# A change to a kernel

A Trainium2 kernel in raw Bass. Each change is traced through the code before it is run; then its result is given, and at the end why.

## The inputs

From the reference program:

~~~python
kernel_name = 'mk_gps_d1_gnn_r8_c06a70'
~~~

The reference program's inputs, by name, type and shape:

~~~text
x: float32 [6250, 512]
src: int32 [100000]
dst: int32 [100000]
L0_gnn_W_src: float32 [512, 512]
L0_gnn_b_src: float32 [512]
L0_gnn_W_dst: float32 [512, 512]
L0_gnn_b_dst: float32 [512]
L0_gnn_W_val: float32 [512, 512]
L0_gnn_b_val: float32 [512]
L0_gnn_attn_l: float32 [8, 64]
L0_gnn_attn_r: float32 [8, 64]
L0_mix_W_qkv: float32 [512, 1536]
L0_mix_random_matrix: float32 [64, 32]
L0_mix_W_out: float32 [512, 512]
L0_mix_b_out: float32 [512]
L0_ffn_Wr: float32 [512, 8]
L0_ffn_W1: float32 [8, 512, 256]
L0_ffn_W2: float32 [8, 256, 512]
~~~

## The kernel

This version passes the check below. Parts that the changes do not touch are left out, as marked.

~~~python
from contextlib import ExitStack
import numpy as np
import concourse.bass as bass
from concourse import mybir
F32 = mybir.dt.float32
F32R = mybir.dt.float32r
I32 = mybir.dt.int32
U16 = mybir.dt.uint16
BF16 = mybir.dt.bfloat16
ALU = mybir.AluOpType
ACT = mybir.ActivationFunctionType
AX = mybir.AxisListType
ENGINE = mybir.EngineType
P = 128
N, D, E = 6250, 512, 100000
H, HF = 8, 64
HD = 32
X, XF = 8, 256
KC = D // P
NT = -(-N // P)
NP = NT * P
U = 16
ET = -(-E // (P * U)) * U
EP = ET * P
ST = ET + NT - 1
NCH = ST // U
KB = -(-ET // P)
TB = -(-ST // P)
HS = ST // 2
BIG = 1.0e30
ROUND = 1.5 * 2.0 ** 23
NEG_SLOPE = 0.2
LN_EPS = 1e-5
V = 4
DH = D + H
SETUP_DMAS, WEIGHT_DMAS, EXPERT_DMAS = 9, 7, 7
RG = 7
NG = NT // RG
TOP = 2
CAP = NP
XT = (TOP * NP - X) // P + X
SPARE = 8
# ... lines 43 to 48 stand in the diff
    "acc_shut", "bk_mm", "blr_set", "c_half", "c_out", "chunk_in0", "chunk_in1", "dlt", "dst_out",
    "dummy_set", "e_gelu", "e_hhi", "e_hmm", "e_ht", "e_htp", "e_lin", "e_out", "e_sub", "e_tp", "e_xhi",
    "e_xt", "e_ymm", "ends_in", "ends_out", "er_mm", "er_split", "ev_tp", "experts_in", "fac_in", "fl_mm",
    "fold_mm", "fold_out", "fold_v", "g_in", "g_mm", "g_out", "g_zero", "hot_t", "jn_den", "jn_m", "jn_x",
    "lg_mm", "lg_tp", "lg_xt", "lk_done", "lk_mm", "local_out", "m_in", "m_tp", "mx_b", "mx_mm", "mx_n1",
    "mx_n2", "mx_norm", "mx_out", "mx_q0", "mx_q1", "mx_q2", "mx_q3", "mx_qn", "mx_st0", "mx_st1", "mx_st2",
    "mx_st3", "p_exp", "p_row", "p_set", "pj_kexp", "pj_kf", "pj_kmin", "pj_ks", "pj_kv", "pj_q", "pj_qf",
    "pj_st0", "pj_st1", "pj_tp", "pj_tt", "pj_v", "pj_vout", "pj_x0", "pj_x1", "pj_x2", "pj_x3", "pj_xhi",
    "pj_xn", "pj_xt", "prep_link", "pw_hi", "pw_lo", "qf_st0", "qf_st1", "r_exp", "r_sum", "r_zeroed",
    "rb_mm", "rescaled", "rows_in0", "rows_in1", "rt_exp", "rt_link", "rt_mask", "rt_pos", "rt_rank",
    "rt_sub", "sc_mm", "sc_out", "sel_in", "sel_mm", "setup_in", "st_agg", "st_eps", "st_inv", "st_seen",
    "start_mm", "step_idx", "step_mm", "step_pv", "tab_begun", "tab_cols", "tab_mm", "tab_rows", "tables_in",
    "tabs_ready", "tabs_ready2", "tok_put", "v_set", "w_hi", "w_lo", "weights_in", "wo_in", "xn_st0",
    "xn_st1", "xn_st2", "xn_st3", "y_slots")
def quarter(j, n=NT, u=4):
    return 16 * ((n - 1 - j) // u + 1)
def chained(first, count, *users):
    done, table = count, {}
    for name, n in users:
        table[name] = (first, done)
        done += n
    return table
REUSED = {
# ... lines 72 to 77 left out
    **chained("rows_in0", 16 * U * NCH // 2, ("cy_in0", 0)),
    **chained("rows_in1", 16 * U * NCH // 2, ("cy_in1", 0)),
# ... lines 80 to 82 left out
    **chained("tables_in", 32, ("tok_cleared", 16), ("ey_st3", 0)),
    **chained("mx_n1", NT, ("act_step", ST)),
    **chained("p_row", 3, ("tok_zero", 1)),
    **chained("st_seen", NT, ("jn_bn", NT)),
    **chained("st_agg", NT, ("jn_ag", NT)),
    **chained("st_eps", NT, ("jn_eps", NT)),
    **chained("st_inv", NT, ("jn_inv", NT)),
    **chained("pj_xn", NT, ("jn_xn", NT)),
}
def turns(eng, body, n=NT, u=2, peeled=1, left=0):
    for t in range(u * peeled):
        body(t, t % u, t // u)
    with eng.Fori(peeled, n // u - left) as i:
        for j in range(u):
# ... lines 97 to 110 stand in the diff
def room_of(eng, d):
    return eng.snap((d & 1) * (2 * D), min_val=0, max_val=2 * D)
def next_tile(eng, d, turn):
    return eng.snap((d + turn).with_bounds(min_val=0, max_val=NT - 1))
def wait_past(eng, sem, t, lag):
    if not isinstance(t, int) or t >= lag:
        eng.wait_ge(sem, t + (1 - lag))
def not_last(t, n=NT):
    return not (isinstance(t, int) and t == n - 1)
def later(t, lag):
    return not isinstance(t, int) or t >= lag
def gps_layer(nc, x, src_rows, dst_rows, dst_last, w_src, b_src, w_dst, b_dst, w_val, b_val, attn_l,
              attn_r, w_qk_t, w_v, r_mat, w_out, b_out, w_r, w_1, w_2, out):
    v_table = nc.dram_tensor("v_table", (NP, DH), F32, kind="Internal").ap()
# ... lines 125 to 133 left out
    def rows(dram, t):
        return dram[bass.ds(t * P, P), :]
    with ExitStack() as ctx:
# ... lines 137 to 141 left out
        col_no = sb("col_no", [P, P])
# ... lines 143 to 158 left out
        chunk_conn = sb("chunk_conn", [H, NCH])
        chunk_dst = sb("chunk_dst", [H, NCH])
# ... lines 161 to 164 left out
        r_all = sb("r_all", [P, H])
# ... lines 166 to 170 left out
        diag = sb("diag", [H, H])
        hot_first = sb("hot_first", [H, P])
        ARENA = 45400
        with nc.sbuf_tensor("arena", [P, ARENA], F32) as arena:
# ... lines 175 to 196 left out
        def at(off, *shape, dt=None):
            n = int(np.prod(shape))
            assert off + n <= ARENA, (off, shape)
            v = arena[:, off:off + n]
            if dt is not None:
                v = v.bitcast(dt)
            if len(shape) == 2:
                v = v.rearrange("p (a b) -> p a b", a=shape[0])
            elif len(shape) == 3:
                v = v.rearrange("p (a b c) -> p a b c", a=shape[0], b=shape[1])
            return v
# ... lines 208 to 226 left out
        first_tab = at(o, NCH // 2 + 1, dt=U16); o += NCH // 2 + 1
        turn_tab = at(o, NCH // 2 + 1, dt=U16); o += NCH // 2 + 1
# ... lines 229 to 258 left out
        s_wqt = at(o, 8, D); o += 8 * D
        s_al = at(o, D); o += D
        s_ar = at(o, D); o += D
        s_bs = at(o, D); o += D
        s_bd = at(o, D); o += D
        assert o <= 26448, o
        o = b_end
        g_mat = at(o, 2, D); o += 2 * D
        ks_diag = at(o, 2, P); o += 2 * P
        qf = at(o, 4, 2, P); o += 8 * P
        xm = at(o, 4, D); o += 4 * D
        norm = [at(o + i * 2 * P, 2 * P) for i in range(2)]; o += 4 * P
        qn = [at(o + i * 2 * P, 2, P) for i in range(2)]; o += 4 * P
# ... lines 272 to 278 stand in the diff
        pen = at(o, 2, P + 1); o += 2 * (P + 1)
        assert o <= 26448, o
        o = b_end
        e_buf = at(o, U, H); o += U * H
        t_fwd = at(o, P); o += P
        t_full = at(o, P); o += P
        m_t = at(o, P); o += P
        acc_kept = at(o, 2, HALF); o += DH
        e_flat = e_buf.rearrange("p s h -> p (s h)")
        e_halves = e_buf.rearrange("p s (i h) -> p s i h", i=2)
        wr = at(wr_at, KC, X)
        w1 = at(w1_at, KC, X * XF)
        w2 = at(w2_at, 2, X * D)
# ... lines 292 to 316 left out
        first = sb("first", [P, 2, RG])
# ... lines 318 to 320 left out
        gates = sb("gates", [P, NT, TOP])
        slot_of = sb("slot_of", [P, NT, TOP], I32)
        e_tiles = sb("e_tiles", [P, X])
        e_cum = sb("e_cum", [P, X])
        e_past = sb("e_past", [P, X])
        e_cols = sb("e_cols", [P, 6])
        x_tab = sb("x_tab", [1, P], U16)
        row_tab = sb("row_tab", [1, P], U16)
        e_idx = sb("e_idx", [P, 8], I32)
        e_start = sb("e_start", [P, X - 1])
        e_shift = sb("e_shift", [P, X - 1])
        er_flat = er_parts.rearrange("p t i h -> p (t i h)")
        er_all_flat = er_all.rearrange("p t h -> p (t h)")
# ... lines 334 to 340 stand in the diff
            if name not in sems:
                sems[name] = sem(name)
            return sems[name]
        for name in SEMAPHORES:
            s(name)
        block = ctx.enter_context(nc.Block())
        def apart(eng, sem_, value):
            if not isinstance(value, int):
                value = eng.to_reg(value)
                eng.wait_ge(s("p_set"), 1)
            eng.wait_ge(sem_, value)
        def past(name, value):
            return s(name), value + REUSED.get(name, (name, 0))[1]
        def by_chunk(w):
            return w.rearrange("(c p) n -> p c n", p=P)
        def bcast(row_ap):
            return row_ap.broadcast_to([P, row_ap.shape[-1]])
# ... lines 358 to 361 left out
        def looked_up(engine, table, t, n, top):
            return nc.values_load_multi_w_load_instructions(
                table[0:1, bass.ds(t, n)], engines=(engine,), min_val=0, max_val=top,
                skip_runtime_bounds_check_because="the tables count edge tiles and node tiles, whatever dst holds")[1]
        def chunk_places(engine, c, n):
            return list(zip(looked_up(engine, first_tab, c, n, NT - 1), looked_up(engine, turn_tab, c, n, 2 ** U - 1)))
        @block.sync
        def _(sp):
            for dst, src in ((dst_f.bitcast(I32), dst_rows.rearrange("(b p) e -> p b e", p=P)),
                             (src_f.bitcast(I32), src_rows.rearrange("(b p) e -> p b e", p=P)),
                             (s_last[0:NT - 1, :].bitcast(I32), dst_last.broadcast_to([NT - 1, ET])),
# ... lines 373 to 375 left out
            def proj(t, j, r):
                wait_past(sp, s("pj_kv"), t, 4)
                sp.dma_start(xs[:, j, :], rows(x, t)).then_inc(s(f"pj_x{j}"), 16)
                if later(t, 3):
                    v_store(t - 3, (j - 3) % 2)
                if later(t, 4):
# ... lines 382 to 403 left out
            def mix(t, j, r):
                if later(t, 4):
# ... lines 406 to 408 left out
                if later(t, 3):
# ... lines 410 to 415 left out
            def tile_store(d, j):
                end, = looked_up(ENGINE.SP, tile_tab, d + 1, 1, past("act_step", ST)[1])
# ... lines 418 to 422 left out
            sp.wait_ge(s("step_mm"), ST)
            sp.wait_ge(s("step_idx"), NCH + 1)
# ... lines 425 to 460 left out
            def experts(t, j, r):
                wait_past(sp, s("e_tp"), t, 8)
                row_, = looked_up(ENGINE.SP, row_tab, t, 1, ROWS - P)
                sp.dma_start(e_idx[:, j:j + 1], token_of[bass.ds(row_, P), :]).then_inc(s(f"ei_in{j}"), 16)
                if later(t, 8):
# ... lines 466 to 484 left out
        def _(pool):
# ... lines 486 to 492 left out
            pool.iota(col_no[:], [[1, P]], base=0, channel_multiplier=0, **kw).then_inc(s("p_set"), 1)
# ... lines 494 to 509 left out
            def deviation(t, slot, r):
                apart(pool, s("st_agg"), t + 1)
                pool.tensor_scalar(ag2[:, slot, 1:2], ag2[:, slot, 1:2], LN_EPS, None, ALU.add).then_inc(s("st_eps"), 1)
                pool.wait_ge(s("st_eps"), t + 1)
                pool.tensor_tensor(ag2[:, slot, 1:2], ag2[:, slot, 1:2], power[:], ALU.pow).then_inc(s("st_inv"), 1)
            turns(pool, deviation)
            pool.wait_ge(s("pj_st0"), 16 * (NT // 2 + 1))
            pool.wait_ge(s("pj_st1"), 16 * (NT // 2))
            pool.wait_ge(s("ends_out"), 1)
            pool.wait_ge(s("g_out"), 2)
            pool.wait_ge(s("local_out"), 2)
            pool.wait_ge(s("tables_in"), 32)
            def look_up(c, j):
                pool.tensor_copy(idx[:, j, :], ends_src[:, bass.ds(c * U, U)]).then_inc(s("step_idx"), 1)
            def values(c, j, r):
                wait_past(pool, s("e_lin"), c, 3)
# ... lines 526 to 533 stand in the diff
            look_up(0, 0)
            turns(pool, values, NCH, 4)
            pool.wait_ge(s("step_pv"), ST)
            pool.wait_ge(*past("act_step", ST))
            pool.wait_ge(*past("fin_st", 16 * NT))
            pool.memset(no_token, 0).then_inc(s("tok_zero"), 1)
            pool.wait_ge(*past("tok_cleared", 16))
            def put_tokens(t):
                pool.wait_ge(s("rt_pos"), t // RG + 1)
                for k in range(TOP):
                    pool.indirect_dma_start(token_of, bass.IndirectOffsetOnAxis(ap=slot_of[:, t, k:k + 1], axis=0),
                                            token_no[:, t:t + 1], None).then_inc(s("tok_put"), 16)
            LAG = RG + 4
            for t in range(NT):
# ... lines 548 to 560 left out
            def fetch(t, j, r):
                apart(pool, *past(f"ei_in{j}", r * 16 + 16))
                if later(t, 4):
                    apart(pool, s("e_tp"), t - 3)
                pool.indirect_dma_start(xg[:, j % 4, :], None, xn_table,
                                        bass.IndirectOffsetOnAxis(ap=e_idx[:, j:j + 1], axis=0)).then_inc(s(f"eg_in{j % 4}"), 16)
# ... lines 567 to 570 left out
            for t in range(NT):
# ... lines 572 to 574 left out
                for k in range(TOP):
                    pool.indirect_dma_start(cy[:, j * TOP + k, :], None, y_table,
                                            bass.IndirectOffsetOnAxis(ap=slot_of[:, t, k:k + 1], axis=0)).then_inc(s(f"cy_in{j}"), 16)
        @block.scalar
        def _(act):
# ... lines 580 to 600 left out
            def keep_q(t, slot, r):
                act.wait_ge(s("pj_kv"), t + 1)
                if later(t, 2):
                    act.wait_ge(s(f"qf_st{slot}"), r * 16)
                act.activation(q_out[:, slot, :], bank[5][:, 0:2 * P], ACT.Copy).then_inc(s("pj_qf"), 1)
            def proj(t, slot, r):
                if later(t, 1):
# ... lines 608 to 628 left out
            def chunk_in(c, b):
                act.dma_start(locals_[:, b, :], local_table[bass.ds(c * U, U), :].rearrange("s e -> (s e)").unsqueeze(0)
                              .broadcast_to([P, U * P])).then_inc(s(f"chunk_in{b}"), 16)
                act.dma_start(pen[:, b, :], pen_table[bass.ds(c * U, U), :].unsqueeze(1).broadcast_to([U, H, P + 1]))\
                    .then_inc(s(f"chunk_in{b}"), 16)
            def factor(c):
                act.wait_ge(s("dlt"), c + 1)
                act.activation(factor_h[:], factor_h[:], ACT.Exp).then_inc(s("r_exp"), 1)
            def weights(c, b):
                act.wait_ge(s("e_sub"), c + 1)
                act.activation(score_cols(b), score_cols(b), ACT.Exp).then_inc(s("p_exp"), 1)
            def snapshot(t, room):
                if later(t, 1):
                    act.wait_ge(*past("act_step", t))
                act.wait_ge(s("step_mm"), t + 2)
                act.activation(halves(fin[:, bass.ds(room, DH)], HALF), halves(ps[:, bass.ds(room, 2 * D)], D)[:, :, 0:HALF],
# ... lines 645 to 668 stand in the diff
            def weights_hi(c):
                hi, w = (w1_hi[c], w1[:, c, :]) if c < KC else (w2_hi[c - KC], w2[:, c - KC, :])
                for i in range(1 + c // KC):
                    cols = slice(i * X * XF, (i + 1) * X * XF)
                    act.activation(hi[:, cols], w[:, cols], ACT.Copy).then_inc(s("w_hi"), 1)
            def group_exp(g):
                act.wait_ge(s("rt_sub"), g + 1)
                act.activation(pr[:], pr[:], ACT.Exp).then_inc(s("rt_exp"), 1)
            def divided(t):
                j = t % 4
                act.wait_ge(s("jn_den"), 2 * t + 2)
                for h in range(H):
                    cols = slice(h // 4 * HALF + h % 4 * HF, h // 4 * HALF + h % 4 * HF + HF)
# ... lines 682 to 703 left out
            def expert(t, slot, r):
# ... lines 705 to 707 left out
                if not (isinstance(t, int) and t == XT - 1):
# ... lines 709 to 716 left out
        def _(dve):
            dve.wait_ge(s("p_set"), 15)
            dve.tensor_scalar(tri[:], col_no[:], p_no[:], None, ALU.is_gt)
            dve.tensor_copy(sel_t[:].rearrange("h (s i) -> h s i", s=U), ident[0:H, 0:H].unsqueeze(1).broadcast_to([H, U, H]))
            dve.tensor_reduce(sel_h[:], ident[:].rearrange("p (s h) -> p h s", s=U), AX.X, ALU.add)
            dve.tensor_reduce(mask_s[:], ident[:].rearrange("p (s h) -> p s h", s=U), AX.X, ALU.add)
            dve.tensor_copy(sel_ends[:, 0, :], ident[:, 0:1].broadcast_to([P, H]))
            dve.tensor_copy(sel_ends[:, 1, :], ident[:, P - 1:P].broadcast_to([P, H]))
            dve.tensor_scalar(taken[:], col_no[:, 0:X], float(CAP), None, ALU.mult).then_inc(s("rt_link"), 1)
# ... lines 726 to 735 left out
            step_of(dve.tensor_reduce(small[0:R_, 0:1], s_last[0:R_, :], AX.X, ALU.add))
# ... lines 737 to 741 left out
            for w, a, b, lo in ((s_w, s_al, s_bs, 0), (s_w2, s_ar, s_bd, H)):
# ... lines 743 to 746 left out
                dve.tensor_reduce(wlr[:, :, lo:lo + H], s_tmp.rearrange("p c (h f) -> p c h f", f=HF), AX.X, ALU.add)\
# ... lines 748 to 753 left out
                dve.tensor_reduce(blr[:, lo:lo + H], s_tmp[:, 0, :].rearrange("p (h f) -> p h f", f=HF), AX.X, ALU.add)\
# ... lines 755 to 819 left out
            power_row, bits = odd[:, 0:U], odd[:, U:U + NCH]
# ... lines 821 to 824 left out
            step_of(dve.tensor_tensor(in_chunks[1], in_chunks[0], power_row.unsqueeze(1).broadcast_to([1, NCH, U]), ALU.mult))
            step_of(dve.tensor_reduce(bits, in_chunks[1], AX.X, ALU.add))
            dve.tensor_copy(turn_tab[0:1, 0:NCH], bits)
            dve.memset(turn_tab[0:1, NCH:NCH + 2], 0)
            dve.tensor_copy(first_tab[0:1, 0:NCH], d_r[:, 0:ST:U])
            dve.memset(first_tab[0:1, NCH:NCH + 2], 0)
# ... lines 831 to 840 left out
            def stats(t, j, r):
# ... lines 842 to 844 left out
                apart(dve, s("st_seen"), t + 1)
# ... lines 846 to 866 left out
            def proj(t, j, r):
                slot = j % 2
                if later(t, 1):
# ... lines 870 to 872 left out
                if not isinstance(t, int) or t < NT - 2:
                    stats(t + 2, (j + 2) % 4, (r if j < 2 else r + 1))
                if later(t, 1):
                    features(t - 1)
                dve.wait_ge(s("sc_mm"), t + 1)
                if later(t, 2):
                    dve.wait_ge(s(f"pj_st{slot}"), ((r * 2 + 1) if j >= 2 else r * 2) * 16)
                parts = bank[7][:, 0:4 * H].rearrange("p (i n) -> p n i", i=2)
                dve.tensor_reduce(halves(vs[:, slot, :], HALF)[:, :, D // 2:], parts[:, 0:H, :].rearrange("p (a h) i -> p a h i", a=2),
                                  AX.X, ALU.add)
                dve.tensor_reduce(er_all_flat[:, bass.ds(t * H, H)], parts[:, H:2 * H, :], AX.X, ALU.add).then_inc(s("sc_out"), 1)
                dve.wait_ge(s("pj_v"), t + 1)
                dve.tensor_tensor(halves(vs[:, slot, :], HALF)[:, :, 0:D // 2], halves(bank[2], D // 2), halves(bv_all, D // 2), ALU.add)\
                    .then_inc(s("pj_vout"), 1)
                if later(t, 1):
# ... lines 888 to 895 left out
            turns(dve, proj, NT, 4, left=1)
# ... lines 897 to 926 left out
            def mix(t, j, r):
# ... lines 928 to 936 left out
                if later(t, 1):
# ... lines 938 to 940 left out
                dve.wait_ge(s("mx_mm"), t + 1)
                dve.tensor_tensor(xm[:, j, :], xm[:, j, :], bank[2 + j % 2], ALU.add).then_inc(s("mx_out"), 1)
            turns(dve, mix, NT, 4)
            mix_out(NT - 1, 0)
            NL = 9
            def link_b(ins, c, k):
                ins.then_inc(s("prep_link"), 1)
                apart(dve, s("prep_link"), c * NL + (k + 1))
            def of_steps(col):
                return col.unsqueeze(2).broadcast_to([P, U, 2])
            def turned_hot(c, b, r):
                dve.wait_ge(s(f"chunk_in{b}"), 32 * (r + 1))
                wait_past(dve, s("er_mm"), c, 1)
# ... lines 954 to 960 stand in the diff
            def run_max(c, b):
                dve.wait_ge(s("ev_tp"), c + 1)
                link_b(dve.tensor_tensor_scan(t_fwd, pen[:, b, 0:P], prep[:, 0:P], -BIG, ALU.add, ALU.max), c, 2)
                link_b(dve.tensor_tensor_scan(t_full[:, ::-1], pen[:, b, 1:P + 1][:, ::-1], t_fwd[:, ::-1], -BIG, ALU.add, ALU.max), c, 3)
                dve.tensor_tensor(b_ends[:], of_steps(mask_s[:]), t_full[:, 0:P:P - 1].unsqueeze(1).broadcast_to([P, U, 2]), ALU.mult)\
                    .then_inc(s("ends_in"), 1)
            def linked(c):
                link_b(dve.tensor_copy(pen_h[:], pens[0:H, bass.ds(c * (2 * U), 2 * U + 1)]), c, 4)
                dve.wait_ge(s("lk_mm"), c + 1)
                link_b(dve.tensor_tensor_scan(g_fwd[:], pen_h[:, 0:2 * U], prep[0:H, P:P + 2 * U], carry[:, 0:1], ALU.add, ALU.max), c, 5)
                dve.tensor_tensor_scan(g_lk[:, ::-1], pen_h[:, 1:2 * U + 1][:, ::-1], g_fwd[:, ::-1], -BIG, ALU.add, ALU.max)\
                    .then_inc(s("lk_done"), 1)
                apart(dve, s("lk_done"), c + 1)
                dve.scalar_tensor_tensor(factor_h[:], carry[:], g_lk[:, 0:1], chunk_conn[:, bass.ds(c, 1)], ALU.subtract, ALU.mult)\
                    .then_inc(s("dlt"), 1)
            def joined_max(c, b):
                dve.wait_ge(s("r_exp"), c + 1)
                dve.tensor_copy(carry[:], g_lk[:, 2 * U - 1:2 * U])
                dve.scalar_tensor_tensor(diag[:], ident[0:H, 0:H], factor_h[:, 0:1], ident[0:H, 0:H], ALU.mult, ALU.subtract)
                dve.tensor_scalar(hot_first[:], col_no[0:H, :], chunk_dst[:, bass.ds(c, 1)], None, ALU.is_equal).then_inc(s("fac_in"), 1)
                dve.wait_ge(s("bk_mm"), c + 1)
                link_b(dve.tensor_tensor(picked[:], prep[:, P + 2 * U:P + 4 * U].rearrange("p (s i) -> p s i", i=2), of_steps(mask_s[:]), ALU.mult), c, 6)
                link_b(dve.tensor_reduce(f_l[:], picked[:].rearrange("p s i -> p i s"), AX.X, ALU.add), c, 7)
                link_b(dve.tensor_tensor_scan(t_fwd, pen[:, b, 0:P], t_full, f_l[:, 0:1], ALU.add, ALU.max), c, 8)
                dve.tensor_tensor_scan(m_t[:, ::-1], pen[:, b, 1:P + 1][:, ::-1], t_fwd[:, ::-1], f_l[:, 1:2], ALU.add, ALU.max)\
                    .then_inc(s("m_in"), 1)
            def shifted(c, b):
                dve.wait_ge(s("m_tp"), c + 1)
                dve.tensor_tensor(score_cols(b), e_halves, prep[:, 2 * P:3 * P].rearrange("p (s i h) -> p s i h", s=U, i=2), ALU.subtract)\
                    .then_inc(s("e_sub"), 1)
            def factored(c):
# ... lines 992 to 998 stand in the diff
                acc = halves(ps[:, bass.ds(base, 2 * D)], D)
                by_head = r_all[:].rearrange("p (i h) -> p i h", i=2)
                weighed(acc_kept, acc[:, :, 0:HALF], by_head)
                dve.tensor_tensor(acc_kept[:, :, D // 2:], acc[:, :, D // 2:HALF], by_head, ALU.mult).then_inc(s("rescaled"), 1)
            def weighed(out_, in_, by_head):
                return dve.tensor_tensor(out_[:, :, 0:D // 2].rearrange("p i (h f) -> p i h f", h=H // 2),
# ... lines 1005 to 1012 stand in the diff
                weighed(v, v, v[:, :, D // 2:]).then_inc(s("step_pv"), 1)
            def chunk(c, b, r, own):
                more = not (isinstance(c, int) and c == NCH - 1)
                n, q = 1 - b, (r if b == 0 else r + 1)
                for i in range(U):
                    if i % V == 0:
                        found(c * U + i, i)
# ... lines 1020 to 1030 stand in the diff
                    elif i == 9:
                        linked(c + 1)
                    elif i == 11:
# ... lines 1034 to 1043 stand in the diff
            scored(0, 0, 0)
            run_max(0, 0)
            linked(0)
# ... lines 1047 to 1053 stand in the diff
                    cols = slice(i * X * XF, (i + 1) * X * XF)
                    dve.wait_ge(s("w_hi"), c + i + 1 if c < KC else KC + 2 * (c - KC) + i + 1)
                    dve.tensor_tensor(lo[:, cols], w[:, cols], hi[:, cols].bitcast(F32), ALU.subtract).then_inc(s("w_lo"), 1)
            def inverted(t):
                j = t % 4
                dve.wait_ge(*past(f"jn_a{j}", 16 * (t // 4 + 1)))
                dve.tensor_scalar_max(r_den[:, j, :].rearrange("p (i h) -> p i h", i=2), halves(da[:, j, :], HALF)[:, :, D // 2:], 1e-16)\
                    .then_inc(s("jn_den"), 1)
                dve.wait_ge(s("jn_den"), 2 * t + 1)
                dve.reciprocal(r_den[:, j, :], r_den[:, j, :]).then_inc(s("jn_den"), 1)
            def join(t):
                j = t % 4
                dve.wait_ge(s("jn_m"), t + 1)
                dve.wait_ge(*past(f"jn_b{j}", 16 * (t // 4 + 1)))
                dve.tensor_tensor(halves(dx[:, j, :], D // 2), halves(da[:, j, :], HALF)[:, :, 0:D // 2], halves(dx[:, j, :], D // 2), ALU.add).then_inc(s("jn_x"), 1)
# ... lines 1069 to 1083 left out
            def over(v, n):
                return v.unsqueeze(2).broadcast_to([P, RG, n])
            def route(g):
                logits = bank[2 + g % 2][:, 0:RG * X].rearrange("p (t e) -> p t e", e=X)
                dve.wait_ge(s("lg_mm"), (g + 1) * RG)
                link(dve.tensor_reduce(lmax[:], logits, AX.X, ALU.max))
                dve.tensor_tensor(pr[:], logits, over(lmax[:], X), ALU.subtract).then_inc(s("rt_sub"), 1)
                dve.wait_ge(s("rt_exp"), g + 1)
                link(dve.tensor_reduce(psum_[:], pr[:], AX.X, ALU.add))
                link(dve.reciprocal(psum_[:], psum_[:]))
                link(dve.tensor_tensor(pr[:], pr[:], over(psum_[:], X), ALU.mult))
                for k in range(TOP):
                    gate = gates[:, g * RG:(g + 1) * RG, k]
                    link(dve.tensor_reduce(gate, pr[:], AX.X, ALU.max))
                    link(dve.tensor_tensor(sel[:, k], pr[:], over(gate, X), ALU.is_equal))
                    link(dve.tensor_tensor(sel[:, k], sel[:, k], rank_w[:].unsqueeze(1).broadcast_to([P, RG, X]), ALU.mult))
                    link(dve.tensor_reduce(first[:, k], sel[:, k], AX.X, ALU.max))
                    link(dve.tensor_tensor(sel[:, k], sel[:, k], over(first[:, k], X), ALU.is_equal))
# ... lines 1102 to 1105 left out
                link(dve.tensor_tensor(place[:], bank[4][:, 0:RG * X].rearrange("p (t e) -> p t e", e=X),
                                       taken[:].unsqueeze(1).broadcast_to([P, RG, X]), ALU.add))
# ... lines 1108 to 1110 left out
                link(dve.tensor_reduce(first[:], sel[:], AX.X, ALU.add))
                dve.tensor_copy(slot_of[:, g * RG:(g + 1) * RG, :].rearrange("p t k -> p k t"), first[:]).then_inc(s("rt_pos"), 1)
# ... lines 1113 to 1127 left out
            link(dve.scalar_tensor_tensor(e_tiles[:], col_no[:, 0:X], -float(CAP), taken[:], ALU.mult, ALU.add))
# ... lines 1129 to 1132 left out
            link(dve.tensor_scalar(e_start[:], col_no[:, 1:X], float(CAP), None, ALU.mult))
            link(dve.tensor_scalar(e_past[:], e_cum[:], p_no[:], None, ALU.is_le))
            link(dve.tensor_reduce(e_cols[:, 0:1], e_past[:], AX.X, ALU.add))
            link(dve.tensor_tensor(e_past[:], e_past[:], e_tiles[:], ALU.mult))
            link(dve.tensor_reduce(e_cols[:, 2:3], e_past[:], AX.X, ALU.add))
# ... lines 1138 to 1148 left out
            def y_out(t, j, r):
                dve.wait_ge(s("e_ymm"), t + 1)
                if later(t, 4):
                    dve.wait_ge(*past(f"ey_st{j}", r * 16))
                dve.tensor_copy(ys[:, j, :], bank[5 + j % 2]).then_inc(s("e_out"), 1)
            def expert(t, j, r):
                slot = j % 2
                if not (isinstance(t, int) and t == XT - 1):
                    x_lo(t + 1, 1 - slot)
                if later(t, 1):
# ... lines 1159 to 1169 left out
            by_slot = slot_flat.unsqueeze(2).broadcast_to([P, NT * TOP, X - 1])
            link(dve.tensor_tensor(later_e, by_slot, e_start[:].unsqueeze(1).broadcast_to([P, NT * TOP, X - 1]), ALU.is_ge))
            link(dve.tensor_tensor(later_e, later_e, e_shift[:].unsqueeze(1).broadcast_to([P, NT * TOP, X - 1]), ALU.mult))
            link(dve.tensor_reduce(slots, later_e, AX.X, ALU.add))
# ... lines 1174 to 1184 left out
        def _(pe):
            def product(dst, pairs, opened=True, closed=True):
                n = len(pairs)
                for i, (a, b) in enumerate(pairs):
                    last = pe.matmul(dst, a, b, start=(opened and i == 0), stop=(closed and i == n - 1))
                return last
# ... lines 1191 to 1194 left out
            def split_product(dst, parts, opened=True, closed=True):
                return product(dst, [pair for a, a_lo, b, b_lo in parts for pair in ((a, b), (a, b_lo), (a_lo, b))],
                               opened, closed)
            pe.wait_ge(s("tab_begun"), 1)
            for i in range(2):
                product(bank[4 + i][:, 0:HS], [(ones[0:NT - 1, :], s_cnt[0:NT - 1, i * HS:(i + 1) * HS])])
            pe.transpose(bank[7][0:1, 0:NT - 1], small[0:NT - 1, 1:2], ident[0:NT - 1, 0:NT - 1]).then_inc(s("start_mm"), 1)
            for b in range(TB):
                w = min(P, ST - b * P)
                last = product(bank[6][0:w, b:b + 1], [(s_cnt[0:NT - 1, b * P:b * P + w], ones[0:NT - 1, 0:1])])
            last.then_inc(s("tab_mm"), 1)
            pe.wait_ge(s("weights_in"), WEIGHT_DMAS * 16)
            for c in range(KC):
                for j in range(8):
                    last = product(bank[c][:, j * HF:(j + 1) * HF], [(s_wqt[:, j, c * P:(c + 1) * P], r_diag)])
# ... lines 1210 to 1212 left out
            for b in range(TB):
# ... lines 1214 to 1217 left out
                product(bank[b // 4][:, at_], [(dst_f[:, kb, :], pick) for kb, pick in picks])
                product(bank[2 + b // 4][:, at_], [(src_f[:, kb, :], pick) for kb, pick in picks])
                last = product(bank[4 + b // 4][0:w, b % 4 * P:b % 4 * P + P], [(pick, dst_f[:, kb, :]) for kb, pick in picks])
            last.then_inc(s("sel_mm"), 1)
            pe.wait_ge(s("dst_out"), 1)
            for e in range(2):
                for i in range(2):
                    last = product(bank[2 * e + i][0:H, 0:HS], [(sel_ends[:, e, :], dst_local[:, i * HS:(i + 1) * HS])])
# ... lines 1226 to 1231 left out
            def projected(dst, slot, hi, lo, t, n):
                if not later(t, 1):
                    pe.wait_ge(s("pw_lo"), n)
                return split_product(dst, [(*x_chunk(slot, c), hi[:, c, :], lo[:, c, :]) for c in range(KC)])
            def scores(t, slot):
                wait_past(pe, s("sc_out"), t, 1)
                if not later(t, 1):
# ... lines 1239 to 1241 left out
                product(dst, [(part, wlr_hl[:, c, :, :].rearrange("p i n -> p (i n)")) for c in range(KC) for part in x_chunk(slot, c)],
                        opened=False).then_inc(s("sc_mm"), 1)
            def kv(t, j):
# ... lines 1245 to 1249 left out
                opened, closed = not later(t, 1), not not_last(t)
                for c in range(2):
                    product(key_sum[c], [(kf[:, c * P:(c + 1) * P], xs[:, j, :])], opened, closed)
                for c in range(2):
                    last = product(bank[5][:, 2 * P + c:2 * P + c + 1], [(kf[:, c * P:(c + 1) * P], real_row[:, bass.ds(t, 1)])])
# ... lines 1255 to 1259 left out
            def proj(t, j, r):
# ... lines 1261 to 1265 left out
                if later(t, 1):
# ... lines 1267 to 1278 left out
            for j in range(KC):
                last = product(bank[2][:, j * HF:(j + 1) * HF],
# ... lines 1281 to 1285 left out
            for c in range(2):
                last = product(bank[c], [(kvt_diag[:, j, :], wo[:, j, :]) for j in (2 * c, 2 * c + 1)])
            last.then_inc(s("g_mm"), 1)
            pe.wait_ge(s("g_out"), 2)
            def mixed(t, slot):
                pe.wait_ge(s("mx_qn"), t + 1)
                wait_past(pe, s("mx_out"), t, 2)
                product(bank[2 + slot], [(qn[slot][:, c, :], g_mat[:, c, :]) for c in range(2)]).then_inc(s("mx_mm"), 1)
            def mix(t, j, r):
                slot = j % 2
                pe.wait_ge(s(f"mx_q{j}"), r * 16 + 16)
                wait_past(pe, s("mx_n1"), t, 2)
                for c in range(2):
                    last = product(bank[slot][:, c * P:(c + 1) * P], [(ks_diag[:, c, :], qf[:, j, c, :])])
                last.then_inc(s("mx_norm"), 1)
                if later(t, 1):
# ... lines 1302 to 1316 stand in the diff
            def gathered_ends(c):
                pe.wait_ge(s("ends_in"), c + 1)
                product(prep[0:H, P:P + 2 * U], [(sel_h[:], b_ends[:].rearrange("p s i -> p (s i)"))]).then_inc(s("lk_mm"), 1)
            def spread_ends(c):
                pe.wait_ge(s("lk_done"), c + 1)
                product(prep[:, P + 2 * U:P + 4 * U], [(sel_t[:], g_lk[:])]).then_inc(s("bk_mm"), 1)
            def turned_max(c):
                pe.wait_ge(s("m_in"), c + 1)
# ... lines 1325 to 1331 stand in the diff
                for h in range(2):
                    last = nothing(ps[:, bass.ds(acc + h * D, HALF)], HALF, opened, closed)
                return last
            def step(t, i, b, d, turn):
# ... lines 1336 to 1342 stand in the diff
                with pe.If(turn):
                    empty(acc, False, True)
                    pe.wait_ge(s("fin_st"), d * 16 + past("fin_st", -16)[1])
                    freed, = looked_up(ENGINE.PE, tile_tab, d, 1, past("act_step", ST)[1])
                    pe.wait_ge(s("act_step"), freed)
# ... lines 1348 to 1353 stand in the diff
                if later(c, 1):
                    pe.wait_ge(s("rescaled"), c)
                    for h in range(2):
                        pe.matmul(ps[:, bass.ds(base + h * D, HALF)], ident[:], acc_kept[:, h, :], start=True, stop=False)
                for i in range(U):
                    turn = turn_of(pe, bits, i)
                    step(c * U + i, i, b, d, turn)
# ... lines 1361 to 1390 stand in the diff
            empty((NT - 1) % 2 * 2 * D, False, True).then_inc(s("step_mm"), 1)
            def logits(t):
                g, i = t // RG, t % RG
                pe.wait_ge(s("lg_xt"), t + 1)
                if i == 0 and g >= 2:
                    pe.wait_ge(s("rt_sub"), g - 1)
                product(bank[2 + g % 2][:, i * X:(i + 1) * X], [(lg_xt[:, t % 2, c * P:(c + 1) * P], wr[:, c, :]) for c in range(KC)])\
                    .then_inc(s("lg_mm"), 1)
            def ranks(g):
                pe.wait_ge(s("rt_mask"), g + 1)
                if g:
                    pe.wait_ge(s("rt_pos"), g)
                by_tile = bank[4][:, 0:RG * X].rearrange("p (t e) -> p t e", e=X)
                pe.matmul(by_tile, tri[:], chosen[:], start=True, stop=False)
                for i in range(RG - 1):
                    n = RG - 1 - i
                    pe.matmul(by_tile[:, i + 1:, :], ones_b[:], chosen[:, i:i + 1, :].broadcast_to([P, n, X]), start=False, stop=(n == 1))
# ... lines 1408 to 1432 left out
            def e_hidden(t, slot, x):
                pe.wait_ge(s("e_xt"), t + 1)
                wait_past(pe, s("e_gelu"), t, 2)
                cols = bass.ds(x * XF, XF)
# ... lines 1437 to 1439 left out
            def e_summed(t, slot, x):
                pe.wait_ge(s("e_ht"), t + 1)
                wait_past(pe, s("e_out"), t, 2)
                cols = bass.ds(x * D, D)
# ... lines 1444 to 1446 left out
            def expert(t, j, r):
                slot = j % 2
                if later(t, 1):
                    before, x = looked_up(ENGINE.PE, x_tab, t - 1, 2, X - 1)
                else:
                    x, = looked_up(ENGINE.PE, x_tab, t, 1, X - 1)
                e_hidden(t, slot, x)
                if not (isinstance(t, int) and t == XT - 1):
                    e_turned(t + 1, (j + 1) % 4, (r if j < 3 else r + 1))
                if later(t, 1):
# ... lines 1457 to 1462 left out
            x, = looked_up(ENGINE.PE, x_tab, XT - 1, 1, X - 1)
# ... lines 1464 to 1502 left out
~~~

## The check

Each version is built for the chip and then run in the instruction-level simulator with its race detector on. The run must end, and the outputs must be finite and agree with the reference within bounds. A version can fail by a data race, a semaphore race, a deadlock, NaN or inf, wrong values, a read of memory that it has not written, or a refusal by the build. The simulator fills memory that was never written with NaN and refuses most reads of bytes that still belong to an earlier tile. The race detector takes semaphore waits and drains, with what follows from them, as order. Queue order serves between TensorE's matmuls and transposes, except in the row-tile case below; on another engine it does not order a compute instruction's write after an earlier compute instruction's read, whatever the distance. It also counts as data races, when nothing orders them, two engines on one PSUM bank and 32-partition quadrant, reads included; two matmuls from different row tiles of one tiling mode into one bank and quadrant; and two Pool instructions in which different Q7 cores both read or both write the same 16 partitions, the cores being counted from each operand's start partition. A wait on an engine's compute instruction covers its earlier compute instructions. Most reads of SBUF or PSUM bytes last written under another tensor's name are refused, padding included.

## Change 1, to the kernel above

~~~diff
--- before.py
+++ after.py
@@ -43,6 +43,7 @@
 ROWS = X * CAP + SPARE * P
 HALF = D // 2 + H // 2
 PREP, DUMMY = 4, 5
+BETWEEN = (2, 4, 6, 7, 9, 10)
 assert NT % RG == 0 and XT <= P and XT - (TOP * NP) // P <= SPARE and ROWS < 2 ** 16 and XT % 8 == 1
 assert NT % 4 == 1 and ST % U == 0 and NCH % 4 == 0 and U * H == P and U % V == 0 and NT * H <= D
 SEMAPHORES = (
@@ -97,14 +98,14 @@
             body(i * u + j, j, i)
     for t in range((n // u - left) * u, n):
         body(t, t % u, t // u)
-def chunks(eng, body, places, ahead):
+def chunks(eng, body, places, ahead, left=1):
     for c in range(2):
         body(c, c, 0, places(c, ahead + 1))
-    with eng.Fori(1, NCH // 2 - 1) as i:
+    with eng.Fori(1, NCH // 2 - left) as i:
         own = places(i * 2, ahead + 2)
         for j in range(2):
             body(i * 2 + j, j, i, own[j:j + ahead + 1])
-    for c in range(NCH - 2, NCH):
+    for c in range(NCH - 2 * left, NCH):
         body(c, c % 2, c // 2, places(c, ahead + 1))
 def turn_of(eng, bits, i):
     return eng.snap((bits >> i) & 1, min_val=0, max_val=1)
@@ -272,7 +273,7 @@
         assert o <= ARENA
         o = 0
         vg = at(o, 2 * U, DH); o += 2 * U * DH
-        hot = at(o, 2, V, P); o += 2 * V * P
+        hot = at(o, U // V, V, P); o += U * P
         fin = at(o, 6 * DH); o += 6 * DH
         hot_t = at(o, U * P // 2, dt=BF16); o += U * P // 2
         locals_ = at(o, U * P, dt=BF16).rearrange("p (b n) -> p b n", b=2); o += U * P
@@ -334,7 +335,7 @@
         ps = ctx.enter_context(nc.psum_tensor("ps", [P, 8 * D], F32))
         bank = [ps[:, i * D:(i + 1) * D] for i in range(8)]
         key_sum = [bank[3], bank[6]]
-        prep = bank[PREP]
+        prep, spread = bank[PREP], bank[7][:, 0:U * 3 * H]
         sems = {}
         def s(name):
             name = REUSED.get(name, (name, 0))[0]
@@ -526,8 +527,8 @@
                 look_up(c + 1, (j + 1) % 4)
                 apart(pool, s("step_idx"), c + 1)
                 for i in range(U):
-                    if later(c, 2):
-                        apart(pool, s("step_mm"), c * U + (i + 1 - 2 * U))
+                    if later(c, 2) and i % 2 == 0:
+                        apart(pool, s("step_mm"), c * U + (i + 2 - 2 * U))
                     pool.indirect_dma_start(vg[:, j % 2 * U + i, :], None, v_table,
                                             bass.IndirectOffsetOnAxis(ap=idx[:, j, i:i + 1], axis=0))\
                         .then_inc(s(f"rows_in{j % 2}"), 16)
@@ -645,24 +646,25 @@
                                ACT.Copy).then_inc(s("act_step"), 1)
             def chunk(c, b, r, own):
                 more = not (isinstance(c, int) and c == NCH - 1)
-                if not (isinstance(c, int) and c >= NCH - 2):
-                    chunk_in(c + 2, b)
                 rooms = looked_up(ENGINE.Activation, room_tab, c * U, U, DUMMY * D)
                 for i in range(U):
                     snapshot(c * U + i, rooms[i])
                     if not more:
                         continue
-                    if i == 10:
+                    if i == 4:
                         factor(c + 1)
-                    elif i == 12:
+                    elif i == 7:
                         weights(c + 1, 1 - b)
+                        if not (isinstance(c, int) and c >= NCH - 3):
+                            chunk_in(c + 3, 1 - b)
             act.wait_ge(s("tables_in"), 32)
             act.wait_ge(s("mx_out"), NT)
             chunk_in(0, 0)
             chunk_in(1, 1)
             factor(0)
             weights(0, 0)
-            chunks(act, chunk, lambda c, n: (None,) * n, 0)
+            chunk_in(2, 0)
+            chunks(act, chunk, lambda c, n: (None,) * n, 0, 2)
             act.wait_ge(s("step_mm"), ST)
             act.wait_ge(*past("fin_st", 16 * NT))
             act.wait_ge(s("experts_in"), EXPERT_DMAS * 16)
@@ -954,7 +956,7 @@
                 dve.tensor_scalar(hot_t, locals_[:, b, :], p_no[:], None, ALU.is_equal).then_inc(s("hot_t"), 1)
             def scored(c, b, r):
                 dve.wait_ge(s("er_mm"), c + 1)
-                link_b(dve.tensor_reduce(e_buf, prep[:, 0:U * 3 * H].rearrange("p (s i h) -> p s h i", s=U, i=3), AX.X, ALU.add), c, 0)
+                link_b(dve.tensor_reduce(e_buf, spread.rearrange("p (s i h) -> p s h i", s=U, i=3), AX.X, ALU.add), c, 0)
                 dve.wait_ge(s(f"rows_in{b}"), 16 * U * (r + 1))
                 link_b(dve.tensor_tensor(e_halves, e_halves, score_cols(b), ALU.add), c, 1)
                 dve.scalar_tensor_tensor(e_flat, e_flat, NEG_SLOPE, e_flat, ALU.mult, ALU.max).then_inc(s("e_lin"), 1)
@@ -992,7 +994,7 @@
                 dve.wait_ge(s("rb_mm"), c)
                 if later(c, 2):
                     apart(dve, s("rescaled"), c - 1)
-                dve.tensor_scalar(r_all[:], bank[7][:, 0:H], 1.0, None, ALU.add).then_inc(s("r_sum"), 1)
+                dve.tensor_scalar(r_all[:], prep[:, 3 * P:3 * P + H], 1.0, None, ALU.add).then_inc(s("r_sum"), 1)
             def rescaled(c, base):
                 apart(dve, s("r_sum"), c)
                 apart(dve, s("acc_shut"), c)
@@ -1005,8 +1007,8 @@
                                          in_[:, :, 0:D // 2].rearrange("p i (h f) -> p i h f", h=H // 2),
                                          by_head.unsqueeze(3).broadcast_to([P, 2, H // 2, HF]), ALU.mult)
             def found(t, i):
-                wait_past(dve, s("step_mm"), t, V + 1)
-                dve.tensor_tensor(hot[:, i // V % 2], col_no[:].unsqueeze(1).broadcast_to([P, V, P]),
+                wait_past(dve, s("step_mm"), t, U - V + 1)
+                dve.tensor_tensor(hot[:, i // V], col_no[:].unsqueeze(1).broadcast_to([P, V, P]),
                                   dst_local[:, bass.ds(t, V)].unsqueeze(2).broadcast_to([P, V, P]), ALU.is_equal)
             def step(i, b):
                 v = halves(vg[:, b * U + i, :], HALF)
@@ -1020,11 +1022,14 @@
                     if i == 0:
                         dve.wait_ge(s("p_exp"), c + 1)
                     step(i, b)
-                    if i == 1 and later(c, 1):
-                        rescaled(c, room_of(dve, own[0][0]))
+                    if i == 3 and later(c, 1):
+                        factored(c)
+                        rescaled(c, room_of(dve, own[0]))
                     if not more:
                         continue
-                    if i == 5:
+                    if i == 4 and not (isinstance(c, int) and c == NCH - 2):
+                        turned_hot(c + 2, b, r + 1)
+                    elif i == 5:
                         scored(c + 1, n, q)
                     elif i == 7:
                         run_max(c + 1, n)
@@ -1034,10 +1039,6 @@
                         joined_max(c + 1, n)
                     elif i == 13:
                         shifted(c + 1, n)
-                    elif i == 14:
-                        factored(c + 1)
-                    elif i == 15 and not (isinstance(c, int) and c == NCH - 2):
-                        turned_hot(c + 2, b, r + 1)
             dve.wait_ge(s("mx_out"), NT)
             dve.memset(halves(ps[:, DUMMY * D:(DUMMY + 2) * D], D)[:, :, 0:HALF], 0.0).then_inc(s("dummy_set"), 1)
             turned_hot(0, 0, 0)
@@ -1047,7 +1048,7 @@
             joined_max(0, 0)
             shifted(0, 0)
             turned_hot(1, 1, 0)
-            chunks(dve, chunk, lambda c, n: chunk_places(ENGINE.DVE, c, n), 0)
+            chunks(dve, chunk, lambda c, n: looked_up(ENGINE.DVE, first_tab, c, n, NT - 1), 0)
             def weights_lo(c):
                 lo, hi, w = (w1_lo[c], w1_hi[c], w1[:, c, :]) if c < KC else (w2_lo[c - KC], w2_hi[c - KC], w2[:, c - KC, :])
                 for i in range(1 + c // KC):
@@ -1302,15 +1303,18 @@
                     mixed(t - 1, 1 - slot)
             turns(pe, mix, NT, 4)
             mixed(NT - 1, 0)
-            def expanded(c, d, bits):
-                pe.wait_ge(s("hot_t"), c + 1)
-                wait_past(pe, s("e_sub"), c, 1)
-                for i in range(U):
-                    last = product(prep[:, i * 3 * H:(i + 1) * 3 * H],
+            def expanded(c, first, n, d, bits):
+                if first == 0:
+                    pe.wait_ge(s("hot_t"), c + 1)
+                    wait_past(pe, s("e_lin"), c, 1)
+                for i in range(first, first + n):
+                    last = product(spread[:, i * 3 * H:(i + 1) * 3 * H],
                                    [(hot_t[:, i * P:(i + 1) * P], er_flat[:, bass.ds(d * (3 * H), 3 * H)])])
                     if i < U - 1:
                         d = next_tile(pe, d, turn_of(pe, bits, i))
-                last.then_inc(s("er_mm"), 1)
+                if first + n == U:
+                    last.then_inc(s("er_mm"), 1)
+                return d
             def turned_e(c):
                 pe.wait_ge(s("e_lin"), c + 1)
                 pe.transpose(prep[:, 0:P], e_flat, ident[:]).then_inc(s("ev_tp"), 1)
@@ -1325,7 +1329,8 @@
                 pe.transpose(prep[:, 2 * P:3 * P], m_t, ident[:]).then_inc(s("m_tp"), 1)
             def factors(c):
                 pe.wait_ge(s("fac_in"), c + 1)
-                product(bank[7][:, 0:H], [(hot_first[:], diag[:])]).then_inc(s("rb_mm"), 1)
+                pe.wait_ge(s("e_sub"), c + 1)
+                product(prep[:, 3 * P:3 * P + H], [(hot_first[:], diag[:])]).then_inc(s("rb_mm"), 1)
             def nothing(dst, n, opened, closed):
                 return pe.matmul(dst, zeros[0:1, 0:P], zeros[0:1, 0:n], start=opened, stop=closed)
             def empty(acc, opened, closed):
@@ -1336,7 +1341,7 @@
                 acc = room_of(pe, d)
                 pe.wait_ge(s("step_pv"), t + 1)
                 for h in range(2):
-                    last = pe.matmul(ps[:, bass.ds(acc + h * D, HALF)], hot[:, i // V % 2, i % V, :],
+                    last = pe.matmul(ps[:, bass.ds(acc + h * D, HALF)], hot[:, i // V, i % V, :],
                                      vg[:, b * U + i, h * HALF:(h + 1) * HALF], start=False, stop=False)
                 last.then_inc(s("step_mm"), 1)
                 other = ((acc + 2 * D) & (4 * D - 1)).with_bounds(min_val=0, max_val=2 * D)
@@ -1348,6 +1353,7 @@
                     empty(other, True, False)
             def chunk(c, b, r, own):
                 d, bits = own[0]
+                d2 = own[2][0] if len(own) > 2 else None
                 base = room_of(pe, d)
                 more = not (isinstance(c, int) and c == NCH - 1)
                 ahead = not (isinstance(c, int) and c >= NCH - 2)
@@ -1361,30 +1367,32 @@
                     d = next_tile(pe, d, turn)
                     if not more:
                         continue
-                    if i == 5:
+                    if i == 1:
                         turned_e(c + 1)
-                    elif i == 7:
+                    elif i == 3:
                         gathered_ends(c + 1)
-                    elif i == 9:
+                    elif i == 5:
                         spread_ends(c + 1)
-                    elif i == 11:
+                    elif i == 8:
+                        turned_max(c + 1)
+                    elif i == 13:
                         factors(c + 1)
-                    elif i == 12:
-                        turned_max(c + 1)
+                    elif i in BETWEEN and ahead:
+                        d2 = expanded(c + 2, BETWEEN.index(i) * 2, 2, d2, own[2][1])
                 if more:
                     empty(room_of(pe, d), False, True).then_inc(s("acc_shut"), 1)
                 if ahead:
-                    expanded(c + 2, *own[2])
+                    expanded(c + 2, 2 * len(BETWEEN), U - 2 * len(BETWEEN), d2, own[2][1])
             pe.wait_ge(s("mx_out"), NT)
             pe.wait_ge(s("dummy_set"), 1)
             pe.wait_ge(s("er_split"), 5)
             begun = chunk_places(ENGINE.PE, 0, 2)
-            expanded(0, *begun[0])
+            expanded(0, 0, U, *begun[0])
             turned_e(0)
             gathered_ends(0)
             spread_ends(0)
             turned_max(0)
-            expanded(1, *begun[1])
+            expanded(1, 0, U, *begun[1])
             empty(0, True, False)
             chunks(pe, chunk, lambda c, n: chunk_places(ENGINE.PE, c, n), 2)
             pe.wait_ge(*past("fin_st", 16 * (NT - 2)))
~~~

### Trace

1. The diff, in order.
   - `BETWEEN` names six slots. `chunks` gains `left`.
   - `hot` grows from 2 to 4 groups, which shifts `fin`, `hot_t`, `locals_` and `pen`.
   - `spread` is bank 7, columns 0:384.
   - Pool waits `step_mm` on even `i` only.
   - ACT moves `factor` to 4, `weights` to 7, and `chunk_in(c + 3, 1 - b)` behind it.
   - `scored` reads `spread`. `factored` reads `prep` 384:392.
   - `found` uses lag 13.
   - DVE moves `factored` to slot 3 of its own chunk and `turned_hot(c + 2)` to slot 4, and looks up `first_tab` only.
   - PE splits `expanded`, which now waits `e_lin`. `factors` adds an `e_sub` wait. The PE slots move.

2. Space. `vg` is 32*520 = 16640, `hot` 2048 (18688), `fin` 3120 (21808), `hot_t` 1024 (22832), `locals_` 2048 (24880), `pen` 258 (25138). The assert allows 26448 words. The shifted buffers are first written after `mx_out` reaches NT on ACT and DVE. Later overlays lie in left-out lines. The build accepts this sum.

3. `chunks` with left=2. ACT runs c = 0, 1, then the loop 2..NCH-5, then integers NCH-4..NCH-1. The guard `c >= NCH - 3` is therefore always tested on integers, and the last load is chunk NCH-1, issued at c = NCH-4. Before the loop, chunks 0, 1 and 2 are loaded, and c = 0 loads 3. Every chunk is loaded once.

4. Does `chunk_in(c + 3, 1 - b)` overwrite live data? The buffer holds chunk c+1. Its readers are `turned_hot(c+1)` (chunk c-1, slot 4), `run_max(c+1)` and `joined_max(c+1)`. All precede `shifted(c+1)` on DVE, whose `e_sub` count c+2 is awaited in `weights(c+1)` just before the load. `chunk_in(2, 0)` follows `weights(0, 0)` likewise. DVE had already waited the earlier count of that semaphore, so the increments cannot mix.

5. `hot`. `found(t)` refills the group used by steps t-16..t-13, which needs `step_mm` ≥ t-12. `wait_past(..., U - V + 1)` gives t+1-13 = t-12. For t = 12 there is no wait and the group is fresh; t = 16 waits 4. PE reads `hot[:, i // V, i % V, :]` after `step_pv` t+1, which follows `found`.

6. Pool. At even i the wait is cU+i+2-2U, so steps i and i+1 of chunk c-2 are complete, covering both slots written next. The i = 14 wait is (c-1)U, reached by PE's last step of chunk c-2. No row is overwritten early.

7. Bank 7. Do DVE's `scored(c+1)` and PE's `expanded(c+2)` meet? The first slice (slot 2) waits `hot_t` c+3 and `e_lin` c+2; the `e_lin` instruction follows the reduce that reads `spread`. `scored(c+1)` waits `er_mm` c+2, placed on the last matmul of `expanded(c+1)`. The slices start at 0, 2, 4, 6, 8, 10, and the tail does 12..15; `d2` is carried through every step and the increment falls only at 16. Each piece is one start/stop matmul, so clearing the bank's written bits loses no sum. The accumulators use banks 0 to 3 and the dummy 5 and 6.

8. Bank 4. PE writes and DVE reads alternate:
   - `turned_e(c+1)` waits `e_lin` c+2, behind `factored(c)` at slot 3.
   - `gathered_ends` waits `ends_in`, behind the `run_max` read.
   - `spread_ends` waits `lk_done`, and `turned_max` waits `m_in`.
   - `factors(c+1)` waits `e_sub` c+2, behind the `shifted` read.
   - `factored(c+1)` waits `rb_mm` c+1.

   The added `e_sub` wait is what keeps PE out of the bank during `shifted`. The Trainium skill's PSUM page counts any two engines in one bank and quadrant as colliding, and this chain leaves no such pair.

9. `expanded` no longer waits `e_sub`. What did that wait order? `shifted(c)` reads `e_buf`, and `scored(c+1)` writes it on the same engine, where a write is not ordered after a read by the queue. Between them DVE waits `p_exp` c+1 in slot 0, and ACT's `weights(c)` had waited `e_sub` c+1. The order survives.

10. Other DVE reuse. `r_all` is rewritten by `factored(c)` after `rescaled` c-1 is awaited. `diag`, `hot_first` and `factor_h` are rewritten in chunk c at slots 9 and 11, after `rb_mm` c at slot 3; for chunk 0 the linked waits inside `joined_max(0)` cover `factor_h`, and `factors(0)` does not exist. `hot_t` is rewritten after `er_mm` c+2. `acc_kept` is rewritten after `acc_shut` c, which follows PE's reads in chunk c-1.

11. Deadlock, middle chunk c.
    - PE's start waits `rescaled` c, from DVE slot 3. DVE needs `p_exp` c+1, `rb_mm` c and `acc_shut` c, all from chunk c-1.
    - DVE slot 4 needs `er_mm` c+2, PE's tail of chunk c-1, and a load issued by ACT in chunk c-1.
    - DVE 5 needs rows for chunk c+1, requiring `step_mm` 16c. DVE 7 needs `ev_tp` from PE 1. DVE 9 needs `lk_mm` from PE 3.
    - DVE 11 needs `bk_mm` from PE 5, released by `lk_done` at DVE 9, and `r_exp` from ACT. ACT reaches `factor` after `snapshot` 4, which wants `step_mm` 16c+6; PE issues step 5 before `spread_ends`.
    - DVE 13 needs `m_tp` from PE 8. ACT's `weights` follows `snapshot` 7, wanting 16c+9, and step 8 is issued before `turned_max`.
    - `found` at slot 12 asks only for 16c.

    No cycle appears.

12. A turn makes PE wait for `act_step`. Closing a tile at step t needs a snapshot at t-1 or earlier, which wants `step_mm` t+1, already issued. At t = 6..8 ACT may sit in `factor`, whose release needs only PE 3. At t = 9 and later it may sit in `weights`, whose release needs only PE 8, already passed. Both waits end.

13. Lookups. DVE's `own[0]` is now a single value from `first_tab`, and `own[j:j+1]` keeps it a list. PE asks 3 or 4 entries, up to index NCH+1; `memset(first_tab[0:1, NCH:NCH + 2], 0)` covers them. `own[2]` exists in every PE call.

14. Start and end. In the chunk phase PE writes bank 7 first after `mx_out` NT. `expanded(1)` waits `hot_t` 2 and `e_lin` 1. At c = NCH-2 `ahead` is false and DVE skips `turned_hot`; slots 5 to 13 still prepare NCH-1, whose `factored` runs at slot 3. The counts match.

15. Weighing. The riskiest access is `factors` writing bank 4 beside `shifted`'s read; `pe.wait_ge(s("e_sub"), c + 1)` closes it, and `e_buf` is closed by the `p_exp` wait. Left-out overlays and register pressure remain the only unknowns. The forecast is a pass.

Verdict before the run: it passes the check (chance of passing: 88 in 100).

### Result

The version passed the check.

## Why change 1 passed

A near version failed with a data race:

~~~text
RaceCondition: Single-core race (core 0)
WRITE(arena) without proper synchronization with prior op READ(arena) which is PE instruction #2486, but this WRITE is only synchronized with PE instructions through #2484.
Prior Instruction I-10863 :  PE Matmult out=[dt.float32@ps_set:R[PE_tmp_10861][[4096, 128], [1, 260]]] in=[dt.float32@arena_set+4940:[[45400, 128], [1, 260]], dt.float32@arena_set+16768:[[45400, 128], [1, 128]]] start_tensor_calc=False stop_tensor_calc=False tile_size=(128, 128) tile_position=(0, 0)  update:S[step_mm]++1
[cut]
~~~

From that version to this one:

~~~diff
--- before.py
+++ after.py
@@ -1342,5 +1342,5 @@
                 pe.wait_ge(s("step_pv"), t + 1)
                 for h in range(2):
-                    last = pe.matmul(ps[:, bass.ds(acc + h * D, HALF)], hot[:, i // V % 2, i % V, :],
+                    last = pe.matmul(ps[:, bass.ds(acc + h * D, HALF)], hot[:, i // V, i % V, :],
                                      vg[:, b * U + i, h * HALF:(h + 1) * HALF], start=False, stop=False)
                 last.then_inc(s("step_mm"), 1)
~~~

The place most easily broken is the widened `hot`. DVE now fills `hot[:, i // V]`, four groups, behind `wait_past(dve, s("step_mm"), t, U - V + 1)`, which asks for `step_mm` ≥ t-12. That covers no step later than t-13, so it is enough only if PE reads the same group. `hot[:, i // V, i % V, :]` in PE's `step` makes it so.

The near version kept `hot[:, i // V % 2, i % V, :]`. Its message fits: 4940 = 9*520 + 260 is the second half of `vg` row 9, and 16768 = 16640 + 128 is `hot` group 0, entry 1. So step 9 read group 0 where DVE had filled group 2. The write is likely the next chunk's first `found`. For t = 16 its wait reaches 4, while step 9 needs 10. The message says the write is ordered only through #2484, two before #2486; likely this order comes from `shifted`, whose `m_tp` wait follows PE's step 8. Steps 8 to 15 would also use selectors made for steps 0 to 7, which gives wrong sums (not run).

The deciding rule comes from the code and message: a refill wait must cover the last reader of that slot.

On a chip. No chip run of this version is shown, and a pass in the simulator leaves that open.

The trace in hindsight. The forecast was right. Step 5 decided it: it matched the refill count t-12 with PE's index, and t = 16 does wait for 4. Step 12 rests on a guess about `tile_tab`, whose contents are left out, and the overlays in step 2 are left out too. Step 11 omits that `expanded` at PE slot 2 waits for `hot_t` c+3, made at DVE slot 4; nothing in DVE slots 0 to 4 needs PE past slot 2, so no cycle follows. The last step ranked bank 4 as the riskiest access, while the near version broke at `hot`. The pass settles the doubts about overlays and the act_step waits in the simulator only.

To carry over. When a ring buffer gains slots and its refill wait is relaxed to match, check that every reader on the other engine uses the new slot index, and recount which last read the relaxed wait covers.
